# A change to a kernel

A Trainium2 kernel in raw Bass. Each change is traced through the code before it is run; then its result is given, and at the end why.

## The inputs

From the reference program:

~~~python
kernel_name = 'mk_prb_d1_jaxref_r8_3bb996'
_drawn_inputs = setup_inputs
def setup_inputs(seed: int=0):
    np.random.seed(seed)
    _w = jnp.asarray
    def _L0_attn_setup():
        import jax, jax.numpy as jnp
        import numpy as np
        H = 8
        LN_EPS = 1e-05
        key = jax.random.key(seed)
        ks = jax.random.split(key, 4)
        B, S, D = (4, 256, 128)
        x = jax.random.normal(ks[0], (B, S, D), dtype=jnp.float32)
        sc = 1.0 / np.sqrt(D)
        Wq = jax.random.normal(ks[1], (D, D), dtype=jnp.float32) * sc
        Wk = jax.random.normal(ks[2], (D, D), dtype=jnp.float32) * sc
        Wv = jax.random.normal(ks[3], (D, D * H), dtype=jnp.float32) * sc
        return {'x': x, 'Wq': Wq, 'bq': jnp.zeros((D,), jnp.float32), 'Wk': Wk, 'bk': jnp.zeros((D,), jnp.float32), 'Wv': Wv, 'bv': jnp.zeros((D * H,), jnp.float32), 'gamma': jnp.ones((D,), jnp.float32), 'beta': jnp.zeros((D,), jnp.float32)}
    _L0_attn_in = _L0_attn_setup()
    def _L0_ffn_setup():
        import jax, jax.numpy as jnp
        import numpy as np
        key = jax.random.key(seed)
        k_x, k_W, k_b, k_ids, k_w = jax.random.split(key, 5)
        N_ADAPTERS, D_OUT, D_IN = (32, 128, 128)
        B, S = (2, 256)
        K = 8
        x = jax.random.normal(k_x, (B, S, D_IN), dtype=jnp.float32)
        W = jax.random.normal(k_W, (N_ADAPTERS, D_OUT, D_IN), dtype=jnp.float32)
        b = jax.random.normal(k_b, (N_ADAPTERS, D_OUT), dtype=jnp.float32)
        ids = jax.random.randint(k_ids, (K,), 0, N_ADAPTERS, dtype=jnp.int64)
        weights = jax.random.uniform(k_w, (K,), dtype=jnp.float32)
        return {'x': x, 'W': W, 'b': b, 'ids': ids, 'weights': weights}
    _L0_ffn_in = _L0_ffn_setup()
    _d = {'L0_attn_x': _L0_attn_in['x'], 'L0_attn_Wq': _L0_attn_in['Wq'], 'L0_attn_bq': _L0_attn_in['bq'], 'L0_attn_Wk': _L0_attn_in['Wk'], 'L0_attn_bk': _L0_attn_in['bk'], 'L0_attn_Wv': _L0_attn_in['Wv'], 'L0_attn_bv': _L0_attn_in['bv'], 'L0_attn_gamma': _L0_attn_in['gamma'], 'L0_attn_beta': _L0_attn_in['beta'], 'L0_ffn_W': _L0_ffn_in['W'], 'L0_ffn_b': _L0_ffn_in['b'], 'L0_ffn_ids': _L0_ffn_in['ids'], 'L0_ffn_weights': _L0_ffn_in['weights']}
    _x0 = _d['L0_attn_x']
    _d['L0_attn_x'] = jax.random.normal(jax.random.fold_in(jax.random.key(seed), 1), (16, 256, 128), dtype=_x0.dtype)
    del _x0
    return _d
def setup_inputs(seed=0):
    import zlib
    import numpy as np
    out = dict(_drawn_inputs(seed))
    spreads = {'L0_attn_bq': (0.0, 0.8),
     'L0_attn_bk': (0.0, 0.8),
     'L0_attn_bv': (0.0, 0.493),
     'L0_attn_gamma': (1.0, 0.6),
     'L0_attn_beta': (0.0, 0.546)}
    factors = {}
    for name, (base, spread) in spreads.items():
        noise = np.random.default_rng([zlib.crc32(name.encode()), seed]).standard_normal(out[name].shape)
        drawn = base * np.exp(spread * noise) if base else spread * noise
        out[name] = jnp.asarray(drawn.astype(out[name].dtype))
    for name, factor in factors.items():
        out[name] = (out[name] * factor).astype(out[name].dtype)
    return out
~~~

## The kernel

This version passes the check below.

~~~python
from contextlib import ExitStack
import concourse.bass as bass
from concourse import mybir
F32 = mybir.dt.float32
BF16 = mybir.dt.bfloat16
I32 = mybir.dt.int32
ALU = mybir.AluOpType
ACT = mybir.ActivationFunctionType
AX = mybir.AxisListType
P = 128
EPS = 1e-5
LEAD_PROJ, LEAD_VALUES = 5, 2
LEAD_SCORES = 14
STACKS, SCRATCHES, TOKENS, VALUES = 5, 8, 8, 6
EARLY_Z, EARLY_SPLIT = 4, 3
def build(nc, x, Wq, bq, Wk, bk, Wv, bv, gamma, beta, W, b, ids, weights, out):
    B, S, D = x.shape
    HG = Wv.shape[1]
    H = HG // D
    DK = D // H
    G = D // H
    K = ids.shape[0]
    N_AD = W.shape[0]
    TT = S // P
    NT = B * TT
    C = D // G
    A = S // C
    STACK = 6 * DK
    ROWS = STACK + 2
    HALF = H // 2
    SCALE = float(DK) ** -0.5
    assert D == P and A == 32 and G * C == D and HALF * A == P
    scratch = nc.dram_tensor("parts_dram", (SCRATCHES, 6, P * S), BF16, kind="Internal").ap()
    x_tiles = x.rearrange("b (t p) d -> p (b t) d", p=P)
    out_tiles = out.rearrange("b (t p) d -> p (b t) d", p=P)
    with ExitStack() as ctx:
        def sb(name, shape, dt=F32):
            return ctx.enter_context(nc.sbuf_tensor(name, shape, dt))
        def ps(name, shape, dt=F32):
            return ctx.enter_context(nc.psum_tensor(name, shape, dt))
        def sem(name):
            return ctx.enter_context(nc.semaphore(name))
        x_flat = sb("x_flat", [P, NT * D])
        x_sb = x_flat[:, :].rearrange("p (n d) -> p n d", d=D)
        wq_sb, wk_sb = sb("wq_sb", [P, D]), sb("wk_sb", [P, D])
        wq_ord, wk_ord = sb("wq_ord", [P, D]), sb("wk_ord", [P, D])
        wqg, wkg = sb("wqg", [P, D]), sb("wkg", [P, D])
        wv_sb = sb("wv_sb", [P, HG])
        bv_sb = sb("bv_sb", [H * G, H])
        wsel = sb("wsel", [P, K, D])
        bsel = sb("bsel", [K, D])
        ids_sb, ids_col = sb("ids_sb", [1, K], I32), sb("ids_col", [K, 1], I32)
        mix_all = sb("mix_all", [P, K])
        mix_col = sb("mix_col", [K, 1])
        mix_rows = sb("mix_rows", [K, P])
        gamma_col, beta_col = sb("gamma_col", [P, 1]), sb("beta_col", [P, 1])
        bq_col, bk_col = sb("bq_col", [P, 1]), sb("bk_col", [P, 1])
        bias_qk = sb("bias_qk", [P, 2])
        ones = sb("ones", [P, P])
        warm = sb("warm", [P, 2])
        zeros = sb("zeros", [P, S])
        ident = sb("ident", [P, P])
        ident_bf = sb("ident_bf", [P, P], BF16)
        mix_ident = sb("mix_ident", [P, K, P])
        beta_bc = sb("beta_bc", [P, P])
        wv_sum = sb("wv_sum", [P, H * G])
        bv_sum, bv_diag = sb("bv_sum", [H * G, 1]), sb("bv_diag", [H * G, P])
        wv_four, wv_two = sb("wv_four", [P, H * G, H // 2]), sb("wv_two", [P, H * G, H // 4])
        w_vy = sb("w_vy", [P, 2 * D])
        adapter_bias, value_bias = sb("adapter_bias", [P, D]), sb("value_bias", [P, TT, G])
        out_bias = sb("out_bias", [P, TT, D])
        bn = sb("bn", [P, NT, 6])
        mean_var = sb("mean_var", [P, NT * 2])
        var_in, std0, rstd0 = sb("var_in", [P, 2, NT]), sb("std0", [P, 2, NT]), sb("rstd0", [P, 2, NT])
        std, rstd = sb("std", [P, 2, NT]), sb("rstd", [P, 2, NT])
        ratio = sb("ratio", [P, NT])
        z = sb("z", [P, 4, TT, D])
        zt_sb = sb("zt_sb", [P, TOKENS, S])
        qk32 = sb("qk32", [P, 2, 2, S])
        rest = sb("rest", [P, 2, 2, S])
        parts = sb("parts", [P, 2, 6, S], BF16)
        stack = sb("stack", [ROWS, STACKS, 2, H, S], BF16)
        nmax = sb("nmax", [P, 2, H * TT])
        nmax_high, nmax_low = sb("nmax_high", [H * TT, 2, P], BF16), sb("nmax_low", [H * TT, 2, P], BF16)
        probs = sb("probs", [P, H, TT, S])
        values = sb("values", [P, VALUES, TT, H, 2 * G])
        adapters = sb("adapters", [P, VALUES, TT, D])
        att = sb("att", [P, 2, TT, C, 2 * G])
        rden = sb("rden", [P, 2, TT, C])
        normed = sb("normed", [P, 2, TT, D])
        summed = sb("summed", [P, 2, TT, D])
        result = sb("result", [P, 2, TT, D])
        max_ps = [ps(f"max_ps{i}", [P, TT, S]) for i in range(2)]
        exp_ps = [ps(f"exp_ps{i}", [P, TT, S]) for i in range(2)]
        out_ps = ps("out_ps", [P, 2 * S])
        zt_ps = ps("zt_ps", [P, 2 * S])
        qk_ps = ps("qk_ps", [P, 2, S])
        vy_ps = ps("vy_ps", [P, TT, 2 * D])
        nmax_ps = zt_ps[0:H * TT, S:S + P]
        bias_ps = exp_ps[0][:, 0, 0:2]
        vbias_ps = exp_ps[0][:, 0, P:2 * P]
        abias_ps = exp_ps[0][:, 1, 0:P]
        adapt_ps = exp_ps[1][:, 0, 0:P]
        x_loaded = [sem(f"x_loaded{i}") for i in range(4)]
        ids_loaded, qk_loaded, wv_loaded = sem("ids_loaded"), sem("qk_loaded"), sem("wv_loaded")
        bias_loaded, bv_loaded = sem("bias_loaded"), sem("bv_loaded")
        mix_loaded, adapters_loaded, abias_loaded = sem("mix_loaded"), sem("adapters_loaded"), sem("abias_loaded")
        ones_ready, ident_ready = sem("ones_ready"), sem("ident_ready")
        pool_setup, ones_rows, dve_setup = sem("pool_setup"), sem("ones_rows"), sem("dve_setup")
        var_ready, std_ready, rstd_ready = sem("var_ready"), sem("std_ready"), sem("rstd_ready")
        wqk_ready, bias_ready = sem("wqk_ready"), sem("bias_ready")
        wv_summed = sem("wv_summed")
        bias_in_psum, vbias_ready, mix_ready = sem("bias_in_psum"), sem("vbias_ready"), sem("mix_ready")
        mixed_in_psum, mixed_in_sbuf = sem("mixed_in_psum"), sem("mixed_in_sbuf")
        value_weights_ready, out_bias_ready = sem("value_weights_ready"), sem("out_bias_ready")
        z_early, z_late = sem("z_early"), sem("z_late")
        zt_in_psum, zt_in_sbuf = sem("zt_in_psum"), sem("zt_in_sbuf")
        qk_in_psum, qk_in_sbuf = sem("qk_in_psum"), sem("qk_in_sbuf")
        split_early, split_late, parts_stored = sem("split_early"), sem("split_late"), sem("parts_stored")
        stack_loaded = [sem(f"stack_loaded{i}") for i in range(STACKS)]
        rows_loaded = [sem(f"rows_loaded{i}") for i in range(STACKS)]
        max_scores, max_done = sem("max_scores"), sem("max_done")
        nmax_in_psum, high_ready, low_ready = sem("nmax_in_psum"), sem("high_ready"), sem("low_ready")
        exp_scores, exp_done, out_in_psum = sem("exp_scores"), sem("exp_done"), sem("out_in_psum")
        vy_in_psum, values_ready, adapters_ready = sem("vy_in_psum"), sem("values_ready"), sem("adapters_ready")
        att_ready, rden_ready, normed_ready = sem("att_ready"), sem("rden_ready"), sem("normed_ready")
        summed_ready, result_ready = sem("summed_ready"), sem("result_ready")
        stored = [sem(f"stored{i}") for i in range(2)]
        def release(engine, semaphore, value):
            if value > 0:
                engine.wait_ge(semaphore, value)
        def z_done(engine, n):
            if n < EARLY_Z:
                engine.wait_ge(z_early, TT * (n + 1))
            else:
                engine.wait_ge(z_late, TT * (n + 1 - EARLY_Z))
        def split_done(engine, n, step):
            if n < 0:
                return
            if n < EARLY_SPLIT:
                engine.wait_ge(split_early, 3 * n + step)
            else:
                engine.wait_ge(split_late, 3 * (n - EARLY_SPLIT) + step)
        def rows_done(engine, n):
            if n >= 0:
                engine.wait_ge(rows_loaded[n % STACKS], 32 * (n // STACKS + 1))
        STATS = [(0, TT), (TT, 4 * TT), (4 * TT, 8 * TT), (8 * TT, NT)]
        LOADS = 3
        def load_adapters(engine, lo, hi):
            engine.wait_ge(ids_loaded, 32)
            for k in range(lo, hi):
                which = engine.value_load(ids_sb[0:1, k:k + 1], min_val=0, max_val=N_AD - 1)
                engine.dma_start(wsel[:, k, :], W[bass.ds(which, 1)].rearrange("n o i -> o (n i)"))\
                      .then_inc(adapters_loaded, 16)
        block = ctx.enter_context(nc.Block())
        @block.sync
        def _(sp):
            sp.dma_start(x_sb[:, 0:TT, :], x_tiles[:, 0:TT, :]).then_inc(x_loaded[0], 16)
            sp.dma_start(gamma_col[:, :], gamma.rearrange("(p a) -> p a", a=1)).then_inc(qk_loaded, 16)
            sp.dma_start(wq_sb[:, :], Wq).then_inc(qk_loaded, 16)
            sp.dma_start(wk_sb[:, :], Wk).then_inc(qk_loaded, 16)
            sp.dma_start(beta_col[:, :], beta.rearrange("(p a) -> p a", a=1)).then_inc(bias_loaded, 16)
            with nc.allow_non_contiguous_dma(reason="two vectors of 128 numbers, reordered"):
                for bias, col in ((bq, bq_col), (bk, bk_col)):
                    sp.dma_start(col[:, :], bias.rearrange("(h k a) -> k h a", k=DK, a=1)).then_inc(bias_loaded, 16)
            lo, hi = STATS[1]
            sp.dma_start(x_sb[:, lo:hi, :], x_tiles[:, lo:hi, :]).then_inc(x_loaded[1], 16)
            sp.dma_start(wv_sb[:, :], Wv).then_inc(wv_loaded, 16)
            def write_parts(n):
                if n >= B:
                    return
                if n >= SCRATCHES:
                    m = n - SCRATCHES
                    sp.wait_ge(stack_loaded[m % STACKS], 16 * LOADS * (m // STACKS + 1))
                split_done(sp, n, 3)
                sp.dma_start(scratch[n % SCRATCHES].rearrange("r (p s) -> p r s", p=P), parts[:, n % 2, :, :])\
                  .then_inc(parts_stored, 16)
            def read_stack(n):
                if n >= B:
                    return
                s = n % STACKS
                release(sp, exp_scores, (n - STACKS + 1) * H)
                sp.wait_ge(parts_stored, 16 * (n + 1))
                row = 0
                for count in (3, 2, 1):
                    sp.dma_start(
                        stack[row:row + count * DK, s, :, :, :].rearrange("r a h s -> r a (h s)"),
                        scratch[n % SCRATCHES, 3 - count:3 + count, :]
                        .rearrange("(a r) (k n) -> (r k) a n", a=2, k=DK)).then_inc(stack_loaded[s], 16)
                    row += count * DK
            def write_rows(n):
                if 0 <= n < B:
                    s = n % STACKS
                    sp.wait_ge(high_ready, n + 1)
                    sp.dma_start(stack[STACK:STACK + 1, s, 0, :, :].rearrange("r h s -> r (h s)"),
                                 nmax_high[:, n % 2, :]).then_inc(rows_loaded[s], 16)
                    sp.wait_ge(low_ready, n + 1)
                    sp.dma_start(stack[STACK + 1:ROWS, s, 0, :, :].rearrange("r h s -> r (h s)"),
                                 nmax_low[:, n % 2, :]).then_inc(rows_loaded[s], 16)
            def store(n):
                if 0 <= n:
                    sp.wait_ge(result_ready, n + 1)
                    sp.dma_start(out_tiles[:, n * TT:(n + 1) * TT, :], result[:, n % 2, :, :])\
                      .then_inc(stored[n % 2], 16)
            load_adapters(sp, 0, 5)
            write_parts(0)
            load_adapters(sp, 5, K)
            read_stack(0)
            lo, hi = STATS[2]
            sp.dma_start(x_sb[:, lo:hi, :], x_tiles[:, lo:hi, :]).then_inc(x_loaded[2], 16)
            write_parts(1)
            lo, hi = STATS[3]
            sp.dma_start(x_sb[:, lo:hi, :], x_tiles[:, lo:hi, :]).then_inc(x_loaded[3], 16)
            for n in range(2, LEAD_PROJ - 2):
                read_stack(n - 1)
                write_parts(n)
            for i in range(-2, B + 1):
                read_stack(i + LEAD_PROJ - 1)
                store(i - 1)
                write_rows(i + 1)
                write_parts(i + LEAD_PROJ)
            for q in stored:
                sp.wait_ge(q, 16 * B // 2)
        @block.gpsimd
        def _(pool):
            pool.memset(ident[:, :], 0.0).then_inc(pool_setup, 1)
            pool.memset(zeros[:, :], 0.0).then_inc(pool_setup, 1)
            pool.wait_ge(pool_setup, 2)
            pool.affine_select(out=ident[:, :], in_=ident[:, :], compare_op=ALU.not_equal, fill=1.0, base=0,
                               pattern=[[-1, P]], channel_multiplier=1).then_inc(ident_ready, 1)
            pool.wait_ge(ident_ready, 1)
            pool.tensor_copy(ident_bf[:, :], ident[:, :]).then_inc(ident_ready, 1)
            pool.wait_ge(qk_loaded, 48)
            for w, ordered in ((wq_sb, wq_ord), (wk_sb, wk_ord)):
                pool.tensor_copy(ordered[:, :].rearrange("p (k h) -> p k h", k=DK),
                                 w[:, :].rearrange("p (h k) -> p k h", k=DK)).then_inc(wqk_ready, 1)
            pool.memset(values[:, :, :, :, G:2 * G], 1.0).then_inc(pool_setup, 1)
            pool.wait_ge(ids_loaded, 32)
            pool.indirect_dma_start(bsel[:, :], None, b, bass.IndirectOffsetOnAxis(ap=ids_col[:, 0:1], axis=0))\
                .then_inc(abias_loaded, 16)
            def slot_ones(s):
                if s:
                    pool.wait_ge(ones_rows, s)
                pool.memset(stack[STACK:ROWS, s, 1, :, :].rearrange("r h s -> r (h s)").bitcast(F32),
                            1.0 + 0.0019378662109375).then_inc(ones_rows, 1)
            pool.wait_ge(pool_setup, 3)
            slot_ones(0)
            slot_ones(1)
            pool.wait_ge(ones_rows, 2)
            pool.wait_ge(wv_loaded, 16)
            summand = wv_sb[:, :].rearrange("p (n j) -> p n j", j=H)
            for done, total in enumerate((wv_four[:, :, :], wv_two[:, :, :],
                                          wv_sum[:, :].rearrange("p (n a) -> p n a", a=1))):
                half = total.shape[2]
                if done:
                    pool.wait_ge(wv_summed, done)
                pool.tensor_tensor(total, summand[:, :, 0:half], summand[:, :, half:2 * half], ALU.add)\
                    .then_inc(wv_summed, 1)
                summand = total
            pool.wait_ge(wv_summed, 3)
            for s in range(2, STACKS):
                slot_ones(s)
            pool.wait_ge(ones_rows, STACKS)
            def normalize(n):
                if EARLY_Z <= n < B:
                    pool.wait_ge(rstd_ready, 2 if n * TT < STATS[2][0] else 3 if n * TT < STATS[3][0] else 4)
                    release(pool, zt_in_psum, n - 3)
                    for t in range(TT):
                        tile = n * TT + t
                        pool.tensor_scalar(z[:, n % 4, t, :], x_sb[:, tile, :], mean_var[:, tile * 2:tile * 2 + 1],
                                           rstd[:, 1, tile:tile + 1], ALU.subtract, ALU.mult).then_inc(z_late, 1)
            def split(n):
                if EARLY_SPLIT <= n < B:
                    done = 3 * (n - EARLY_SPLIT)
                    qk_n, rest_n = qk32[:, n % 2, :, :], rest[:, n % 2, :, :]
                    low, middle, high = parts[:, n % 2, 0:6:5, :], parts[:, n % 2, 1:5:3, :], parts[:, n % 2, 2:4, :]
                    pool.wait_ge(qk_in_sbuf, 2 * n + 2)
                    split_done(pool, n - 2, 3)
                    pool.tensor_tensor(rest_n, qk_n, high, ALU.subtract).then_inc(split_late, 1)
                    pool.wait_ge(split_late, done + 1)
                    pool.tensor_copy(middle, rest_n).then_inc(split_late, 1)
                    pool.wait_ge(split_late, done + 2)
                    pool.tensor_tensor(low, rest_n, middle, ALU.subtract).then_inc(split_late, 1)
            def divide(n):
                if 0 <= n < B:
                    pool.wait_ge(rden_ready, n + 1)
                    pool.tensor_tensor(
                        normed[:, n % 2, :, :].rearrange("p t (c g) -> p (t c) g", g=G),
                        att[:, n % 2, :, :, 0:G].rearrange("p t c g -> p (t c) g"),
                        rden[:, n % 2, :, :].rearrange("p t (c a) -> p (t c) a", a=1).to_broadcast([P, TT * C, G]),
                        ALU.mult).then_inc(normed_ready, 1)
                    pool.wait_ge(normed_ready, n + 1)
                    pool.wait_ge(summed_ready, n + 1)
                    release(pool, stored[n % 2], 16 * (n // 2))
                    pool.tensor_tensor(result[:, n % 2, :, :].rearrange("p t d -> p (t d)"),
                                       normed[:, n % 2, :, :].rearrange("p t d -> p (t d)"),
                                       summed[:, n % 2, :, :].rearrange("p t d -> p (t d)"), ALU.add)\
                        .then_inc(result_ready, 1)
            def add_tokens(n):
                if 0 <= n < B:
                    pool.wait_ge(adapters_ready, TT * (n + 1))
                    release(pool, result_ready, n - 1)
                    pool.tensor_tensor(summed[:, n % 2, :, :].rearrange("p t d -> p (t d)"),
                                       adapters[:, n % VALUES, :, :].rearrange("p t d -> p (t d)"),
                                       x_flat[:, n * TT * D:(n + 1) * TT * D], ALU.add).then_inc(summed_ready, 1)
            def output_bias():
                pool.wait_ge(mixed_in_sbuf, 3)
                for t in range(TT):
                    last = pool.tensor_tensor(
                        out_bias[:, t, :].rearrange("p (c g) -> p c g", g=G),
                        adapter_bias[:, :].rearrange("p (c g) -> p c g", g=G),
                        value_bias[:, t:t + 1, :].to_broadcast([P, C, G]), ALU.add)
                last.then_inc(out_bias_ready, 1)
            for n in range(EARLY_Z, LEAD_PROJ):
                normalize(n)
            for i in range(-2, B + 1):
                if i == -2:
                    output_bias()
                normalize(i + LEAD_PROJ + 2)
                divide(i - 1)
                split(i + LEAD_PROJ)
                add_tokens(i)
        @block.scalar
        def _(act):
            act.dma_start(ids_sb[:, :], ids.rearrange("(a k) -> a k", a=1)).then_inc(ids_loaded, 16)
            act.dma_start(ids_col[:, :], ids.rearrange("(k a) -> k a", a=1)).then_inc(ids_loaded, 16)
            act.wait_ge(ones_ready, 1)
            nc.scalar.activation(warm[:, 0:1], ones[:, 0:1], ACT.Sqrt)
            act.dma_start(mix_all[:, :], weights.rearrange("(a k) -> a k", a=1).to_broadcast([P, K]))\
               .then_inc(mix_loaded, 16)
            act.dma_start(mix_col[:, :], weights.rearrange("(k a) -> k a", a=1)).then_inc(mix_loaded, 16)
            act.dma_start(bv_sb[:, :], bv.rearrange("(n j) -> n j", j=H)).then_inc(bv_loaded, 16)
            def roots(group):
                lo, hi = STATS[group]
                act.wait_ge(var_ready, 2 * group + 2)
                nc.scalar.activation(std0[:, :, lo:hi], var_in[:, :, lo:hi], ACT.Sqrt).then_inc(std_ready, 1)
            def diagonals(lo, hi):
                for k in range(lo, hi):
                    nc.scalar.activation(mix_ident[:, k, :], ident[:, :], ACT.Copy, scale=mix_all[:, k:k + 1])\
                        .then_inc(mix_ready, 1)
            def mixed():
                act.wait_ge(mixed_in_psum, 1)
                nc.scalar.activation(w_vy[:, D:2 * D], adapt_ps, ACT.Copy).then_inc(mixed_in_sbuf, 1)
                nc.scalar.activation(adapter_bias[:, :], abias_ps, ACT.Copy).then_inc(mixed_in_sbuf, 1)
                for t in range(TT):
                    for j in range(HALF):
                        q, head = slice(A * j, A * j + A), (t * HALF + j) * G
                        last = nc.scalar.activation(value_bias[q, t, :], vbias_ps[q, head:head + G], ACT.Copy)
                last.then_inc(mixed_in_sbuf, 1)
            def exponential(n, u):
                if 0 <= n < B:
                    act.wait_ge(exp_scores, n * H + u + 1)
                    if u % HALF == 0:
                        release(act, out_in_psum, 2 * n + u // HALF - 1)
                    nc.scalar.activation(probs[:, u, :, :], exp_ps[u % 2][:, :, :], ACT.Exp, scale=SCALE)\
                        .then_inc(exp_done, 1)
            def tokens(n):
                if n < B:
                    act.wait_ge(zt_in_psum, n + 1)
                    release(act, vy_in_psum, n - TOKENS + 1)
                    nc.scalar.activation(zt_sb[:, n % TOKENS, :], zt_ps[:, 0:S], ACT.Copy).then_inc(zt_in_sbuf, 1)
            def queries_keys(n, side):
                if n < B:
                    if side == 0:
                        act.wait_ge(qk_in_psum, n + 1)
                        split_done(act, n - 2, 1)
                        release(act, parts_stored, 16 * (n - 1))
                        if n == 0:
                            act.wait_ge(bias_ready, 1)
                    bias = bias_qk[:, side:side + 1]
                    nc.scalar.activation(qk32[:, n % 2, side, :], qk_ps[:, side, :], ACT.Identity, bias=bias)
                    nc.scalar.activation(parts[:, n % 2, 2 + side, :], qk_ps[:, side, :], ACT.Identity, bias=bias)\
                        .then_inc(qk_in_sbuf, 1)
            def maxima(n):
                if 0 <= n < B:
                    act.wait_ge(nmax_in_psum, n + 1)
                    rows_done(act, n - 2)
                    nc.scalar.activation(nmax_high[:, n % 2, :], nmax_ps, ACT.Copy).then_inc(high_ready, 1)
            def value_columns(n):
                if 0 <= n < B:
                    act.wait_ge(vy_in_psum, n + 1)
                    release(act, out_in_psum, 2 * (n - VALUES) + 2)
                    if n == 0:
                        act.wait_ge(pool_setup, 3)
                    for t in range(TT):
                        last = nc.scalar.activation(values[:, n % VALUES, t, :, 0:G],
                                                    vy_ps[:, t, 0:D].rearrange("p (h g) -> p h g", g=G), ACT.Copy)
                    last.then_inc(values_ready, 1)
            roots(0)
            tokens(0)
            queries_keys(0, 0)
            queries_keys(0, 1)
            roots(1)
            tokens(1)
            act.wait_ge(mix_loaded, 32)
            act.wait_ge(ident_ready, 1)
            diagonals(0, 2)
            for n in range(1, LEAD_PROJ - 2):
                queries_keys(n, 0)
                queries_keys(n, 1)
                tokens(n + 1)
                diagonals(2 * n, 2 * n + 2)
            diagonals(2 * LEAD_PROJ - 4, K)
            roots(2)
            for i in range(-2, B + 1):
                exponential(i, 0)
                queries_keys(i + LEAD_PROJ, 0)
                if i == -2:
                    mixed()
                exponential(i, 1)
                queries_keys(i + LEAD_PROJ, 1)
                exponential(i, 2)
                maxima(i + 1)
                exponential(i, 3)
                value_columns(i + LEAD_VALUES)
                if i == -2:
                    roots(3)
                    nc.scalar.activation(warm[:, 1:2], ones[:, 0:1], ACT.Exp)
                exponential(i, 4)
                exponential(i, 5)
                exponential(i, 6)
                tokens(i + LEAD_PROJ + 1)
                exponential(i, 7)
        @block.vector
        def _(dve):
            done = [0]
            def link(ins):
                done[0] += 1
                ins.then_inc(dve_setup, 1)
                dve.wait_ge(dve_setup, done[0])
            mv = mean_var[:, :].rearrange("p (n a) -> p n a", a=2)
            def tile_statistics(lo, hi):
                for n in range(lo, hi):
                    last = nc.vector.bn_stats(bn[:, n, :], x_sb[:, n, :])
                link(last)
                for n in range(lo, hi):
                    last = nc.vector.bn_aggr(mv[:, n, :], bn[:, n, :])
                link(last)
            def variances(group):
                lo, hi = STATS[group]
                nc.vector.tensor_scalar(var_in[:, 0, lo:hi], mv[:, lo:hi, 1], EPS, None, ALU.add).then_inc(var_ready, 1)
                nc.vector.tensor_scalar(var_in[:, 1, lo:hi], mv[:, lo:hi, 1], 1.0 + EPS, EPS * EPS,
                                        ALU.mult, ALU.add).then_inc(var_ready, 1)
            def statistics(group):
                dve.wait_ge(x_loaded[group], 16)
                tile_statistics(*STATS[group])
                variances(group)
            def deviations(group):
                lo, hi = STATS[group]
                v, s0, r0 = var_in[:, :, lo:hi], std0[:, :, lo:hi], rstd0[:, :, lo:hi]
                s1, r1 = std[:, :, lo:hi], rstd[:, :, lo:hi]
                dve.wait_ge(std_ready, group + 1)
                link(nc.vector.reciprocal(r0, s0))
                link(nc.vector.tensor_tensor(s1, v, r0, ALU.mult))
                link(nc.vector.tensor_tensor(s1, s1, s0, ALU.add))
                link(nc.vector.tensor_scalar(s1, s1, 0.5, None, ALU.mult))
                nc.vector.reciprocal(r1, s1).then_inc(rstd_ready, 1)
                dve.wait_ge(rstd_ready, group + 1)
                link(nc.vector.tensor_tensor(ratio[:, lo:hi], std[:, 1, lo:hi], rstd[:, 0, lo:hi], ALU.mult))
            def normalize(n):
                if n < EARLY_Z:
                    for t in range(TT):
                        tile = n * TT + t
                        nc.vector.tensor_scalar(z[:, n % 4, t, :], x_sb[:, tile, :], mean_var[:, tile * 2:tile * 2 + 1],
                                                rstd[:, 1, tile:tile + 1], ALU.subtract, ALU.mult).then_inc(z_early, 1)
            def split(n):
                if n < EARLY_SPLIT:
                    qk_n, rest_n = qk32[:, n % 2, :, :], rest[:, n % 2, :, :]
                    low, middle, high = parts[:, n % 2, 0:6:5, :], parts[:, n % 2, 1:5:3, :], parts[:, n % 2, 2:4, :]
                    dve.wait_ge(qk_in_sbuf, 2 * n + 2)
                    nc.vector.tensor_tensor(rest_n, qk_n, high, ALU.subtract).then_inc(split_early, 1)
                    dve.wait_ge(split_early, 3 * n + 1)
                    nc.vector.tensor_copy(middle, rest_n).then_inc(split_early, 1)
                    dve.wait_ge(split_early, 3 * n + 2)
                    nc.vector.tensor_tensor(low, rest_n, middle, ALU.subtract).then_inc(split_early, 1)
            def weights():
                dve.wait_ge(qk_loaded, 48)
                for w, scaled in ((wq_sb, wqg), (wk_sb, wkg)):
                    nc.vector.tensor_scalar(scaled[:, :].rearrange("p (k h) -> p k h", k=DK),
                                            w[:, :].rearrange("p (h k) -> p k h", k=DK),
                                            gamma_col[:, :], None, ALU.mult).then_inc(wqk_ready, 1)
            def biases():
                dve.wait_ge(bias_in_psum, 1)
                dve.wait_ge(bias_loaded, 48)
                nc.vector.tensor_tensor(bias_qk[:, 0:1], bias_ps[:, 0:1], bq_col[:, :], ALU.add)
                nc.vector.tensor_tensor(bias_qk[:, 1:2], bias_ps[:, 1:2], bk_col[:, :], ALU.add).then_inc(bias_ready, 1)
            def value_biases():
                dve.wait_ge(bv_loaded, 16)
                link(nc.vector.tensor_reduce(bv_sum[:, :], bv_sb[:, :], AX.X, ALU.add))
                nc.vector.tensor_scalar(bv_diag[:, :], ident[:, :], bv_sum[:, :], None, ALU.mult)
                nc.vector.tensor_scalar(beta_bc[:, :], ones[:, :], beta_col[:, :], None, ALU.mult)
                dve.wait_ge(mix_loaded, 32)
                nc.vector.tensor_scalar(mix_rows[:, :], ones[0:K, :], mix_col[:, :], None, ALU.mult)\
                    .then_inc(vbias_ready, 1)
                dve.wait_ge(wv_summed, 3)
                nc.vector.tensor_scalar(w_vy[:, 0:D], wv_sum[:, :], gamma_col[:, :], None, ALU.mult)\
                    .then_inc(value_weights_ready, 1)
            def maximum(n, u):
                if 0 <= n < B:
                    if u == 0:
                        release(dve, nmax_in_psum, n - 1)
                    dve.wait_ge(max_scores, n * H + u + 1)
                    nc.vector.tensor_reduce(nmax[:, n % 2, u * TT:(u + 1) * TT], max_ps[u % 2][:, :, :], AX.X,
                                            ALU.max, negate=True).then_inc(max_done, 1)
            def maxima_low(n):
                if 0 <= n < B:
                    dve.wait_ge(high_ready, n + 1)
                    rows_done(dve, n - 2)
                    nc.vector.tensor_tensor(nmax_low[:, n % 2, :], nmax_ps, nmax_high[:, n % 2, :], ALU.subtract)\
                        .then_inc(low_ready, 1)
            def mixture(n):
                if 0 <= n < B:
                    if n == 0:
                        dve.wait_ge(out_bias_ready, 1)
                    dve.wait_ge(values_ready, n + 1)
                    release(dve, summed_ready, n - VALUES + 1)
                    for t in range(TT):
                        tile = n * TT + t
                        nc.vector.scalar_tensor_tensor(adapters[:, n % VALUES, t, :], vy_ps[:, t, D:2 * D],
                                                       ratio[:, tile:tile + 1], out_bias[:, t, :],
                                                       ALU.mult, ALU.add).then_inc(adapters_ready, 1)
            def attended(n):
                if 0 <= n < B:
                    dve.wait_ge(out_in_psum, 2 * n + 2)
                    release(dve, normed_ready, n - 1)
                    nc.vector.transpose(att[:, n % 2, :, :, :].rearrange("p t c g -> p (t c) g"),
                                        out_ps[:, :].rearrange("p (t a c) -> p t c a", t=TT, c=C))\
                        .then_inc(att_ready, 1)
            def denominators(n):
                if 0 <= n < B:
                    dve.wait_ge(att_ready, n + 1)
                    nc.vector.reciprocal(rden[:, n % 2, :, :], att[:, n % 2, :, :, G]).then_inc(rden_ready, 1)
            nc.vector.memset(ones[:, :], 1.0).then_inc(ones_ready, 1)
            statistics(0)
            deviations(0)
            normalize(0)
            weights()
            biases()
            statistics(1)
            deviations(1)
            normalize(1)
            normalize(2)
            split(0)
            value_biases()
            normalize(3)
            for n in range(1, EARLY_SPLIT):
                split(n)
            statistics(2)
            deviations(2)
            def ahead(n, u):
                maximum(n + (u + LEAD_SCORES) // H, (u + LEAD_SCORES) % H)
            for i in range(-2, B + 1):
                ahead(i, 0)
                ahead(i, 1)
                attended(i - 1)
                denominators(i - 1)
                ahead(i, 2)
                ahead(i, 3)
                maxima_low(i + 1)
                if i == -2:
                    statistics(3)
                ahead(i, 4)
                mixture(i + LEAD_VALUES)
                ahead(i, 5)
                if i == -2:
                    deviations(3)
                ahead(i, 6)
                ahead(i, 7)
        @block.tensor
        def _(pe):
            issued = {"zt": 0, "nmax": 0}
            pe.wait_ge(ident_ready, 2)
            def keep_warm(count):
                for _ in range(count):
                    nc.tensor.matmul(out_ps[:, :], ident_bf[:, :], zeros[:, :].bitcast(BF16), start=True, stop=True,
                                     skip_group_check=True)
            def biases():
                pe.wait_ge(wqk_ready, 4)
                pe.wait_ge(bias_loaded, 48)
                nc.tensor.matmul(bias_ps[:, 0:1], wq_ord[:, :], beta_col[:, :], start=True, stop=True)
                nc.tensor.matmul(bias_ps[:, 1:2], wk_ord[:, :], beta_col[:, :], start=True, stop=True)\
                  .then_inc(bias_in_psum, 1)
            def mixing():
                pe.wait_ge(bias_ready, 1)
                pe.wait_ge(vbias_ready, 1)
                pe.wait_ge(wv_summed, 3)
                nc.tensor.matmul(vbias_ps, beta_bc[:, :], wv_sum[:, :], start=True, stop=False)
                nc.tensor.matmul(vbias_ps, ones[:, :], bv_diag[:, :], start=False, stop=True)
                pe.wait_ge(abias_loaded, 16)
                nc.tensor.matmul(abias_ps, mix_rows[:, :], bsel[:, :], start=True, stop=True)
                pe.wait_ge(mix_ready, K)
                pe.wait_ge(adapters_loaded, 16 * K)
                for k in range(K):
                    last = nc.tensor.matmul(adapt_ps, wsel[:, k, :], mix_ident[:, k, :],
                                            start=(k == 0), stop=(k == K - 1))
                last.then_inc(mixed_in_psum, 1)
            def score(n, u):
                if 0 <= n < B:
                    s = n % STACKS
                    if u == 0:
                        pe.wait_ge(stack_loaded[s], 16 * LOADS * (n // STACKS + 1))
                    release(pe, max_done, n * H + u - 1)
                    for t in range(TT):
                        last = nc.tensor.matmul(max_ps[u % 2][:, t, :], stack[0:STACK, s, 0, u, t * P:(t + 1) * P],
                                                stack[0:STACK, s, 1, u, :], start=True, stop=True)
                    last.then_inc(max_scores, 1)
            def ahead(n, u):
                score(n + (u + LEAD_SCORES) // H, (u + LEAD_SCORES) % H)
            def shifted(n, u):
                if 0 <= n < B:
                    s = n % STACKS
                    if u == 0:
                        rows_done(pe, n)
                        if n < STACKS:
                            pe.wait_ge(ones_rows, n + 1)
                    release(pe, exp_done, n * H + u - 1)
                    if n * H + u < 2:
                        pe.wait_ge(mixed_in_sbuf, 3)
                    for t in range(TT):
                        last = nc.tensor.matmul(exp_ps[u % 2][:, t, :], stack[:, s, 1, u, t * P:(t + 1) * P],
                                                stack[:, s, 0, u, :], start=True, stop=True)
                    last.then_inc(exp_scores, 1)
            def product(n, group):
                if 0 <= n < B:
                    pe.wait_ge(exp_done, n * H + (group + 1) * HALF)
                    if group == 0:
                        pe.wait_ge(values_ready, n + 1)
                        release(pe, att_ready, n)
                    for t in range(TT):
                        for j in range(HALF):
                            u = group * HALF + j
                            last = nc.tensor.matmul(out_ps[j * A:(j + 1) * A, group * S:(group + 1) * S],
                                                    values[:, n % VALUES, t, u, :], probs[:, u, t, :],
                                                    start=(t == 0), stop=(t == TT - 1), skip_group_check=True)
                    last.then_inc(out_in_psum, 1)
            def transposes(n):
                if n < B:
                    z_done(pe, n)
                    release(pe, zt_in_sbuf, issued["zt"])
                    release(pe, low_ready, issued["nmax"])
                    for t in range(TT):
                        last = nc.tensor.transpose(zt_ps[:, t * P:(t + 1) * P], z[:, n % 4, t, :], ident[:, :])
                    last.then_inc(zt_in_psum, 1)
                    issued["zt"] += 1
            def maxima(n):
                if 0 <= n < B:
                    pe.wait_ge(max_done, n * H + H)
                    release(pe, zt_in_sbuf, issued["zt"])
                    release(pe, low_ready, issued["nmax"])
                    nc.tensor.transpose(nmax_ps, nmax[:, n % 2, :], ident[:, :]).then_inc(nmax_in_psum, 1)
                    issued["nmax"] += 1
            def queries_keys(n):
                if n < B:
                    pe.wait_ge(zt_in_sbuf, n + 1)
                    release(pe, qk_in_sbuf, 2 * n)
                    for side, w in enumerate((wqg, wkg)):
                        last = nc.tensor.matmul(qk_ps[:, side, :], w[:, :], zt_sb[:, n % TOKENS, :],
                                                start=True, stop=True)
                    last.then_inc(qk_in_psum, 1)
            def values_adapters(n):
                if 0 <= n < B:
                    if n == 0:
                        pe.wait_ge(value_weights_ready, 1)
                        pe.wait_ge(mixed_in_sbuf, 3)
                    pe.wait_ge(zt_in_sbuf, n + 1)
                    release(pe, adapters_ready, n * TT)
                    for t in range(TT):
                        last = nc.tensor.matmul(vy_ps[:, t, :], zt_sb[:, n % TOKENS, t * P:(t + 1) * P], w_vy[:, :],
                                                start=True, stop=True)
                    last.then_inc(vy_in_psum, 1)
            keep_warm(7)
            transposes(0)
            biases()
            queries_keys(0)
            keep_warm(4)
            transposes(1)
            for n in range(1, LEAD_PROJ - 2):
                queries_keys(n)
                transposes(n + 1)
                keep_warm(4)
            mixing()
            for i in range(-2, B + 1):
                ahead(i, 0)
                shifted(i, 0)
                queries_keys(i + LEAD_PROJ)
                ahead(i, 1)
                shifted(i, 1)
                product(i - 1, 1)
                ahead(i, 2)
                shifted(i, 2)
                ahead(i, 3)
                maxima(i + 1)
                shifted(i, 3)
                values_adapters(i + LEAD_VALUES)
                ahead(i, 4)
                shifted(i, 4)
                ahead(i, 5)
                shifted(i, 5)
                transposes(i + LEAD_PROJ + 1)
                ahead(i, 6)
                shifted(i, 6)
                product(i, 0)
                ahead(i, 7)
                shifted(i, 7)
    return nc
_INS = ['L0_attn_x', 'L0_attn_Wq', 'L0_attn_bq', 'L0_attn_Wk', 'L0_attn_bk', 'L0_attn_Wv', 'L0_attn_bv',
        'L0_attn_gamma', 'L0_attn_beta', 'L0_ffn_W', 'L0_ffn_b', 'L0_ffn_ids', 'L0_ffn_weights']
_OUTS = [((16, 256, 128), 'float32')]
def kernel(**inputs):
    import numpy as _np
    import concourse.bacc as _bacc
    from concourse import mybir as _mybir
    from concourse.bass_utils import run_bass_kernel_spmd as _run
    nc = _bacc.Bacc("TRN2", target_bir_lowering=False, num_devices=1)
    arrays, args = {}, []
    for name in _INS:
        a = _np.ascontiguousarray(inputs[name])
        arrays[f"in_{name}_dram"] = a
        args.append(nc.dram_tensor(f"in_{name}_dram", a.shape, _mybir.dt.from_np(a.dtype), kind="ExternalInput").ap())
    for i, (shape, dtype) in enumerate(_OUTS):
        dt = _mybir.dt.from_np(_np.dtype(dtype))
        args.append(nc.dram_tensor(f"out_{i}_dram", shape, dt, kind="ExternalOutput").ap())
    build(nc, *args)
    r = _run(nc, [arrays], core_ids=[0])
    return r.results[0]["out_0_dram"]
~~~

## The check

Each version is built for the chip and then run in the instruction-level simulator with its race detector on. The run must end, and the outputs must be finite and agree with the reference within bounds. A version can fail by a data race, a semaphore race, a deadlock, NaN or inf, wrong values, a read of memory that it has not written, or a refusal by the build. The simulator fills memory that was never written with NaN and refuses most reads of bytes that still belong to an earlier tile. The race detector takes semaphore waits and drains, with what follows from them, as order. Queue order serves between TensorE's matmuls and transposes, except in the row-tile case below; on another engine it does not order a compute instruction's write after an earlier compute instruction's read, whatever the distance. It also counts as data races, when nothing orders them, two engines on one PSUM bank and 32-partition quadrant, reads included; two matmuls from different row tiles of one tiling mode into one bank and quadrant; and two Pool instructions in which different Q7 cores both read or both write the same 16 partitions, the cores being counted from each operand's start partition. A wait on an engine's compute instruction covers its earlier compute instructions. Most reads of SBUF or PSUM bytes last written under another tensor's name are refused, padding included.

## Change 1, to the kernel above

~~~diff
--- before.py
+++ after.py
@@ -9,10 +9,10 @@
 AX = mybir.AxisListType
 P = 128
 EPS = 1e-5
-LEAD_PROJ, LEAD_VALUES = 5, 2
+LEAD_PROJ, LEAD_VALUES = 6, 2
 LEAD_SCORES = 14
-STACKS, SCRATCHES, TOKENS, VALUES = 5, 8, 8, 6
-EARLY_Z, EARLY_SPLIT = 4, 3
+STACKS, SCRATCHES, TOKENS, VALUES = 5, 8, 9, 6
+EARLY_Z, EARLY_SPLIT = 3, 3
 def build(nc, x, Wq, bq, Wk, bk, Wv, bv, gamma, beta, W, b, ids, weights, out):
     B, S, D = x.shape
     HG = Wv.shape[1]
@@ -144,7 +144,7 @@
         def rows_done(engine, n):
             if n >= 0:
                 engine.wait_ge(rows_loaded[n % STACKS], 32 * (n // STACKS + 1))
-        STATS = [(0, TT), (TT, 4 * TT), (4 * TT, 8 * TT), (8 * TT, NT)]
+        STATS = [(0, TT), (TT, 3 * TT), (3 * TT, 8 * TT), (8 * TT, NT)]
         LOADS = 3
         def load_adapters(engine, lo, hi):
             engine.wait_ge(ids_loaded, 32)
@@ -163,9 +163,9 @@
             with nc.allow_non_contiguous_dma(reason="two vectors of 128 numbers, reordered"):
                 for bias, col in ((bq, bq_col), (bk, bk_col)):
                     sp.dma_start(col[:, :], bias.rearrange("(h k a) -> k h a", k=DK, a=1)).then_inc(bias_loaded, 16)
-            lo, hi = STATS[1]
-            sp.dma_start(x_sb[:, lo:hi, :], x_tiles[:, lo:hi, :]).then_inc(x_loaded[1], 16)
-            sp.dma_start(wv_sb[:, :], Wv).then_inc(wv_loaded, 16)
+            for group in range(1, 3):
+                lo, hi = STATS[group]
+                sp.dma_start(x_sb[:, lo:hi, :], x_tiles[:, lo:hi, :]).then_inc(x_loaded[group], 16)
             def write_parts(n):
                 if n >= B:
                     return
@@ -202,16 +202,18 @@
                     sp.wait_ge(result_ready, n + 1)
                     sp.dma_start(out_tiles[:, n * TT:(n + 1) * TT, :], result[:, n % 2, :, :])\
                       .then_inc(stored[n % 2], 16)
-            load_adapters(sp, 0, 5)
+            load_adapters(sp, 0, 4)
             write_parts(0)
-            load_adapters(sp, 5, K)
             read_stack(0)
-            lo, hi = STATS[2]
-            sp.dma_start(x_sb[:, lo:hi, :], x_tiles[:, lo:hi, :]).then_inc(x_loaded[2], 16)
+            sp.dma_start(wv_sb[:, :], Wv).then_inc(wv_loaded, 16)
+            load_adapters(sp, 4, 6)
             write_parts(1)
+            read_stack(1)
             lo, hi = STATS[3]
             sp.dma_start(x_sb[:, lo:hi, :], x_tiles[:, lo:hi, :]).then_inc(x_loaded[3], 16)
-            for n in range(2, LEAD_PROJ - 2):
+            load_adapters(sp, 6, K)
+            write_parts(2)
+            for n in range(3, LEAD_PROJ - 2):
                 read_stack(n - 1)
                 write_parts(n)
             for i in range(-2, B + 1):
@@ -314,7 +316,7 @@
             for n in range(EARLY_Z, LEAD_PROJ):
                 normalize(n)
             for i in range(-2, B + 1):
-                if i == -2:
+                if i == -1:
                     output_bias()
                 normalize(i + LEAD_PROJ + 2)
                 divide(i - 1)
@@ -392,28 +394,34 @@
             queries_keys(0, 1)
             roots(1)
             tokens(1)
+            queries_keys(1, 0)
+            queries_keys(1, 1)
+            tokens(2)
+            queries_keys(2, 0)
+            queries_keys(2, 1)
+            roots(2)
             act.wait_ge(mix_loaded, 32)
             act.wait_ge(ident_ready, 1)
-            diagonals(0, 2)
-            for n in range(1, LEAD_PROJ - 2):
-                queries_keys(n, 0)
-                queries_keys(n, 1)
-                tokens(n + 1)
-                diagonals(2 * n, 2 * n + 2)
-            diagonals(2 * LEAD_PROJ - 4, K)
-            roots(2)
+            diagonals(0, K)
+            tokens(3)
+            queries_keys(3, 0)
+            queries_keys(3, 1)
+            tokens(4)
             for i in range(-2, B + 1):
                 exponential(i, 0)
                 queries_keys(i + LEAD_PROJ, 0)
-                if i == -2:
+                if i == -1:
                     mixed()
                 exponential(i, 1)
                 queries_keys(i + LEAD_PROJ, 1)
                 exponential(i, 2)
                 maxima(i + 1)
                 exponential(i, 3)
-                value_columns(i + LEAD_VALUES)
-                if i == -2:
+                if i == -1:
+                    value_columns(0)
+                if i > -2:
+                    value_columns(i + LEAD_VALUES)
+                if i == -1:
                     roots(3)
                     nc.scalar.activation(warm[:, 1:2], ones[:, 0:1], ACT.Exp)
                 exponential(i, 4)
@@ -541,12 +549,11 @@
             normalize(1)
             normalize(2)
             split(0)
+            statistics(2)
+            split(1)
+            deviations(2)
+            split(2)
             value_biases()
-            normalize(3)
-            for n in range(1, EARLY_SPLIT):
-                split(n)
-            statistics(2)
-            deviations(2)
             def ahead(n, u):
                 maximum(n + (u + LEAD_SCORES) // H, (u + LEAD_SCORES) % H)
             for i in range(-2, B + 1):
@@ -557,12 +564,13 @@
                 ahead(i, 2)
                 ahead(i, 3)
                 maxima_low(i + 1)
-                if i == -2:
+                if i == -1:
+                    mixture(0)
                     statistics(3)
                 ahead(i, 4)
-                mixture(i + LEAD_VALUES)
+                mixture(i + LEAD_VALUES if i > -2 else -1)
                 ahead(i, 5)
-                if i == -2:
+                if i == -1:
                     deviations(3)
                 ahead(i, 6)
                 ahead(i, 7)
@@ -677,8 +685,6 @@
             for n in range(1, LEAD_PROJ - 2):
                 queries_keys(n)
                 transposes(n + 1)
-                keep_warm(4)
-            mixing()
             for i in range(-2, B + 1):
                 ahead(i, 0)
                 shifted(i, 0)
@@ -691,7 +697,11 @@
                 ahead(i, 3)
                 maxima(i + 1)
                 shifted(i, 3)
-                values_adapters(i + LEAD_VALUES)
+                if i == -1:
+                    mixing()
+                    values_adapters(0)
+                if i > -2:
+                    values_adapters(i + LEAD_VALUES)
                 ahead(i, 4)
                 shifted(i, 4)
                 ahead(i, 5)
~~~

### Trace

1. The diff, hunk by hunk.
 - Constants: `LEAD_PROJ` 5→6, `TOKENS` 8→9 (one more `zt_sb` slot, 1 KiB per partition), `EARLY_Z` 4→3. `EARLY_SPLIT` stays 3.
 - `STATS`: groups become (0,2), (2,6), (6,16), (16,32).
 - SP prologue: x group 2 is loaded with group 1; `wv_sb` moves behind `read_stack(0)`; adapter loads become 0–4, 4–6, 6–K; `read_stack(1)` and `write_parts(2)` become explicit, then `range(3, 4)`.
 - Pool: `output_bias()` moves to i == -1.
 - ACT: prologue rewritten; `mixed`, `value_columns(0)` and `roots(3)` move to i == -1.
 - DVE: `normalize(3)` dropped, `statistics(2)` and `deviations(2)` interleaved with `split(1)` and `split(2)`; `mixture(0)`, `statistics(3)`, `deviations(3)` at i == -1.
 - PE: inner `keep_warm(4)` and the early `mixing()` removed; `mixing()` and `values_adapters(0)` at i == -1.

2. Tokens and z. The PE prologue issues `transposes(0)`, `(1)`, then n = 1..3 gives `queries_keys(1..3)` and `transposes(2..4)`. The loop gives `queries_keys(i + 6)` and `transposes(i + 7)`, so 4 and 5 at i = -2: contiguous. ACT has `tokens(0..4)` and `queries_keys(0..3)` before the loop, then `tokens(5)` and `queries_keys(4)`: contiguous. For z, DVE makes 0, 1, 2; Pool makes `range(3, 6)`, then `normalize(i + 8)` starts at 6: contiguous. For n = 3, `n * TT` = 6 is not below `STATS[2][0]` = 6, so the wait is `rstd_ready` 3, which is group 2 holding tiles 6 and 7. This closes.

3. Slot reuse of `zt_sb`. `tokens(n)` writes slot n % 9 after `release(act, vy_in_psum, n - TOKENS + 1)`, that is n - 8, which is `values_adapters(n - 9)` finished; PE's earlier `queries_keys(n - 9)` is covered by the same wait. z slot n % 4 waits `zt_in_psum` n - 3, which is `transposes(n - 4)`. Both close.

4. Does the moved `wv_sb` load starve anything? Pool blocks at `pool.wait_ge(wv_loaded, 16)` until SP has passed `read_stack(0)`, which needs `parts_stored` 16 and so `split(0)` on DVE. Ahead of that, DVE needs `bias_in_psum`, whose PE matmuls wait `wqk_ready` 4: two from Pool before the block, two from DVE. No Pool work after the block is needed for `split(0)`. This closes.

5. Does the DVE/ACT prologue interlock? DVE runs `split(0)`, `statistics(2)`, `split(1)`, `deviations(2)`, `split(2)`. ACT runs `queries_keys(1)`, `tokens(2)`, `queries_keys(2)`, then `roots(2)`. `queries_keys(2, 0)` waits `split_early` 1 and `parts_stored` 16, both from `split(0)`. `roots(2)` waits `var_ready` 6 from `statistics(2)`. `deviations(2)` waits `std_ready` 3 from `roots(2)`. No cycle so far.

6. Is every split made by somebody? The writers:
 - DVE `split(n)` is guarded by `if n < EARLY_SPLIT:`, and the calls are 0, 1, 2.
 - Pool `split(n)` is guarded by `if EARLY_SPLIT <= n < B:`, and its only call is `split(i + LEAD_PROJ)`.
 
 Before the change i = -2 gave `split(3)`. With `LEAD_PROJ` = 6 it gives `split(4)`. The Pool prologue loop `for n in range(EARLY_Z, LEAD_PROJ):` calls only `normalize(n)`. No line issues `split(3)`.

7. What waits on it? `split_done(engine, 3, step)` becomes `split_late` ≥ 3·0 + step. SP's prologue at n = 3 runs `read_stack(2)` and then `write_parts(3)`, which waits `split_late` ≥ 3. The only increments to `split_late` are in Pool's `split`.

8. Could `split(4)` supply those three counts by accident? For n = 4, `done = 3 * (n - EARLY_SPLIT)` = 3. Its leading waits are `qk_in_sbuf` 10 and `split_done(pool, 2, 3)` = `split_early` 9. ACT's `queries_keys(4, 0)` waits `split_done` of 2 step 1 (`split_early` 7) and `parts_stored` 48; SP issues `write_parts(2)` before reaching the stuck one, so 48 arrives. PE's `queries_keys(4)` waits `zt_in_sbuf` 5 and `qk_in_sbuf` 8, both available; at i = -2 PE's scores ahead of it are `ahead(-2, 0)`, batch -1, skipped. So Pool can issue the first `tensor_tensor` of `split(4)`, raising `split_late` to 1. The next line is `pool.wait_ge(split_late, done + 1)`, that is ≥ 4. The value is 1 and the next increments stand behind this wait on the same engine. Pool stops for ever.

9. The remaining engines. SP stays at `write_parts(3)` needing 3, so `read_stack(3)`, `write_rows(0)` and all stores are never issued. ACT at i = -1 reaches `queries_keys(5, 0)`: `split_done` of 3 step 1 is `split_late` ≥ 1, met by the wrong batch's increment, but the following `parts_stored` 64 needs `write_parts(3)` and never comes. PE therefore stalls when it needs `mixed()` at i = -1, behind that ACT wait. No engine left can raise `split_late` past 1.

10. Could a race be reported before the stop? `queries_keys(4)` overwrites `qk32[:, 0]` and `parts[:, 0]` after `split_early` 7 and `parts_stored` 48, so `split(2)`'s read of `qk32` and the store of batch 2 are finished. `split(4)` writes `rest[:, 0]` after `split_early` 9. ACT's misread count at step 9 guards an overwrite of `qk32[:, 1]` that sits behind the unmet `parts_stored` 64, so it never executes. `parts_stored` has one DMA in flight at a time: write 0, read 0, write 1, read 1, write 2, read 2, each read waiting the full count. This agrees with the Trainium skill's DMA page, where only the full 16 means that the data has landed.

11. The rest, briefly. `mixing()` at i == -1 writes `exp_ps` banks before `shifted(0, 0)`, which waits `mixed_in_sbuf` 3. `value_columns(0)`, `mixture(0)` and `values_adapters(0)` each occur once, and `values_adapters(1)` waits `adapters_ready` 2 from `mixture(0)`, which DVE can reach without it. `read_stack(5)` at i = 0 would wait `exp_scores` 8, which needs only `write_rows(0)` from SP's i = -1. None of these adds an earlier fault.

12. Weighing. One fault, certain on every schedule: batch 3 is never split because the Pool loop's first call moved from 3 to 4 while `EARLY_SPLIT` and the DVE calls stopped at 2. SP waits for `split_late` 3 and Pool for 4 while the count stays at 1. The earlier instructions are ordered, so the expected first failure is a hang.

Verdict before the run: it deadlocks (chance of passing: 2 in 100).

### Result

The version deadlocked.

~~~text
DeadlockException: Deadlock detected!
simulate(): machine quiescent with 22 timeline(s) still parked — deadlock:
  core 0 I-1434: parked on SemWait { wait: SyncWait { sync_type: semaphore, id: 152, ant_name: Some("high_ready"), wait_mode: sem_ge_imm, wait_value: Some(1), wait_reg: None }, receive_overhead_ns: 7 }
  core 0 I-197: parked on SemWait { wait: SyncWait { sync_type: semaphore, id: 137, ant_name: Some("split_late"), wait_mode: sem_ge_imm, wait_value: Some(3), wait_reg: None }, receive_overhead_ns: 0 }
  core 0 I-2032: parked on SemWait { wait: SyncWait { sync_type: semaphore, id: 127, ant_name: Some("mixed_in_sbuf"), wait_mode: sem_ge_imm, wait_value: Some(3), wait_reg: None }, receive_overhead_ns: 12 }
  core 0 I-447: parked on SemWait { wait: SyncWait { sync_type: semaphore, id: 137, ant_name: Some("split_late"), wait_mode: sem_ge_imm, wait_value: Some(4), wait_reg: None }, receive_overhead_ns: 35 }
  core 0 I-778: parked on SemWait { wait: SyncWait { sync_type: semaphore, id: 138, ant_name: Some("parts_stored"), wait_mode: sem_ge_imm, wait_value: Some(64), wait_reg: None }, receive_overhead_ns: 8 }
[cut]
~~~

## Trying a fix

Steps 6 to 9 found this: I-197 on `split_late` 3 matches SP's `write_parts(3)`, I-447 on 4 Pool's `split(4)`, I-778 on `parts_stored` 64 ACT's `queries_keys(5, 0)`. The listing is cut. The repair must supply `split(3)` on Pool ahead of `split(4)`.

~~~diff
--- before.py
+++ after.py
@@ -316,4 +316,6 @@
             for n in range(EARLY_Z, LEAD_PROJ):
                 normalize(n)
+            for n in range(EARLY_SPLIT, LEAD_PROJ - 2):
+                split(n)
             for i in range(-2, B + 1):
                 if i == -1:
~~~

The new range holds only 3, so Pool's splits run 3, 4, 5 and `split_late` reaches 3 for SP. `split(3)` waits `qk_in_sbuf` 8 and `split_early` 6, which need z tokens 0 to 3, already normalized, and no later Pool work. The risk is a fault that the stop hid at i = -1, in the moved `mixing()` and `mixture(0)`; their waits, followed round the engines, close without a cycle. A pass is likely. Chance of passing: 87 in 100.

The patched version passed the check.

The run confirms that the missing batch-3 split was the only fault the check finds, and that the moved `mixing()` and `mixture(0)` hid none; the patched version was not run on a chip. The patch cures the fault and gives up no part of the change: Pool runs `split(3)` between `normalize(5)` and `normalize(6)`, as in the kernel above. No printed line shows a second place to mend; the change's other hunks were not tested alone.

## Why change 1 failed

The deciding rule is in the code: a `wait_ge` whose increments are never issued cannot end. Before the change, Pool's first `split(i + LEAD_PROJ)` began at 5 - 2 = 3, exactly where the guard `if n < EARLY_SPLIT:` stopped the vector engine, so the two ranges met. A chip would hang too; the Trainium skill's page on debugging hangs lists unsatisfiable semaphore waits as a cause.

The trace in hindsight. Steps 6 to 8 decided it, and what they enumerate holds.

In step 11, "needs only `write_rows(0)` from SP's i = -1" holds of what SP issues in that turn, but it is false as a full list of what `exp_scores` 8 needs. `shifted(0, u)` also waits for `ones_rows` 1, `exp_done` up to 6 and, for its first two heads, `mixed_in_sbuf` 3. All but the first of the exponentials stand in one queue behind `queries_keys(6, 0)`, which waits for `parts_stored` 16·5 = 80. The deadlock does not rest on this, and the patched version passed with those waits in place.

The first result settles step 10's question: no race was reported before the stop.

To carry over. When a software pipeline's lead changes, or the index at which one call site hands a stage over to another, list every batch index each call site issues and check that the union has no gap and no index twice. Check too that cumulative waits still count the intended batch's increments.
